# A change to a kernel

A Trainium2 kernel in Tile for eight cores. Each change is traced through the code before it is run; then its result is given, and at the end why.

## The inputs

From the reference program:

~~~python
kernel_name = 'mk_prb_d1_jaxref_r8_09409d'
~~~

The reference program's inputs, by name, type and shape, before any split over the cores:

~~~text
L0_attn_x: bfloat16 [32, 256, 128]
L0_attn_Wq: bfloat16 [128, 128]
L0_attn_bq: bfloat16 [128]
L0_attn_Wk: bfloat16 [128, 128]
L0_attn_bk: bfloat16 [128]
L0_attn_Wv: bfloat16 [128, 128]
L0_attn_bv: bfloat16 [128]
L0_attn_Wo: bfloat16 [128, 128]
L0_attn_bo: bfloat16 [128]
L0_ffn_w_router: bfloat16 [128, 8]
L0_ffn_w1: bfloat16 [8, 128, 256]
L0_ffn_w3: bfloat16 [8, 128, 256]
L0_ffn_w2: bfloat16 [8, 256, 128]
L0_ffn_sw1: bfloat16 [128, 256]
L0_ffn_sw3: bfloat16 [128, 256]
L0_ffn_sw2: bfloat16 [256, 128]
~~~

## The kernel

This version passes the check below.

~~~python
import concourse.bass as bass
import concourse.tile as tile
from concourse import mybir
from concourse.libnrt import logical_to_physical_core_id, PhysicalAddress
from concourse.replica_groups import get_dma_mask_from_physical
from contextlib import ExitStack
BF = mybir.dt.bfloat16
F32 = mybir.dt.float32
ALU = mybir.AluOpType
ACT = mybir.ActivationFunctionType
AX = mybir.AxisListType
ET = mybir.EngineType
CH = [(0, 512), (512, 256), (768, 256)]
def input_shard_spec():
    return {"L0_attn_x": (("core_a", "core_b", "hbm"), None, None)}
def kernel(tc, ins, outs):
    nc = tc.nc
    ins = {k: (v if isinstance(v, bass.AP) else v[:]) for k, v in ins.items()}
    x = ins["L0_attn_x"]
    out = outs[0] if isinstance(outs[0], bass.AP) else outs[0][:]
    NT = 8
    with ExitStack() as ctx:
        ctx.enter_context(nc.allow_low_precision("bf16 data"))
        ctx.enter_context(nc.allow_non_contiguous_dma("weight layouts"))
        cp = ctx.enter_context(tc.sbuf_pool(name="const", bufs=1))
        wk = ctx.enter_context(tc.sbuf_pool(name="work", bufs=3))
        psb = ctx.enter_context(tc.psum_pool(name="psb", bufs=3))
        psm = ctx.enter_context(tc.psum_pool(name="psm", bufs=1))
        dr = ctx.enter_context(tc.tile_pool(name="dr", bufs=1, space=bass.MemoryType.DRAM))
        xs = cp.tile([128, NT, 128], BF, name="xs")
        xv = x.rearrange("b (i p) d -> p (b i) d", p=128)
        wnat = [cp.tile([128, 128], BF, name=f"wnat{j}") for j in range(4)]
        wr = cp.tile([128, 8], BF, name="wr")
        brow = cp.tile([1, 4, 128], BF, name="brow")
        w1 = cp.tile([128, 9, 256], BF, name="w1")
        w3 = cp.tile([128, 9, 256], BF, name="w3")
        w2 = cp.tile([128, 9, 2, 128], BF, name="w2")
        xr = [cp.tile([128, n], BF, name=f"xr{c}") for c, (_, n) in enumerate(CH)]
        order = ExitStack()
        order.enter_context(tc.manual_schedule(
            engines={ET.Activation, ET.PE, ET.DVE, ET.Pool, ET.SP}))
        def ldx(c):
            nc.sync.dma_start(out=xs[:, 2 * c:2 * c + 2, :], in_=xv[:, 2 * c:2 * c + 2, :])
        def ldb(j):
            nc.gpsimd.dma_start(out=brow[:, j, :], in_=ins["L0_attn_" + ("bq", "bk", "bv", "bo")[j]].unsqueeze(0))
        ldx(0)
        nc.scalar.dma_start(out=wnat[1][:], in_=ins["L0_attn_Wk"])
        nc.scalar.dma_start(out=wnat[0][:], in_=ins["L0_attn_Wq"])
        nc.scalar.dma_start(out=wnat[2][:], in_=ins["L0_attn_Wv"])
        nc.scalar.preload_act_table_set("exp_and_others")
        ldx(1)
        ldx(2)
        ldx(3)
        nc.sync.dma_start(out=wr[:], in_=ins["L0_ffn_w_router"])
        nc.sync.dma_start(out=w1[:, 8, :], in_=ins["L0_ffn_sw1"])
        nc.sync.dma_start(out=w3[:, 8, :], in_=ins["L0_ffn_sw3"])
        nc.sync.dma_start(out=wnat[3][:], in_=ins["L0_attn_Wo"])
        nc.sync.dma_start(out=w2[:, 8, :, :], in_=ins["L0_ffn_sw2"].rearrange("(c p) d -> p c d", p=128))
        for e0 in (0, 4):
            nc.sync.dma_start(out=w1[:, e0:e0 + 4, :], in_=ins["L0_ffn_w1"][e0:e0 + 4].rearrange("e d h -> d e h"))
            nc.sync.dma_start(out=w3[:, e0:e0 + 4, :], in_=ins["L0_ffn_w3"][e0:e0 + 4].rearrange("e d h -> d e h"))
            for e in range(e0, e0 + 4):
                nc.sync.dma_start(out=w2[:, e, :, :],
                                  in_=ins["L0_ffn_w2"][e].rearrange("(c p) d -> p c d", p=128))
        for c, (t0, n) in enumerate(CH):
            nc.sync.dma_start(out=xr[c][:],
                              in_=x.flatten_outer_dims()[t0:t0 + n].rearrange("(p q) d -> p (q d)", p=128))
        ident = cp.tile([128, 128], BF, name="ident")
        nc.gpsimd.memset(ident[:], 1.0)
        nc.gpsimd.affine_select(out=ident[:], in_=ident[:], pattern=[[-1, 128]], compare_op=ALU.is_equal,
                                fill=0.0, base=0, channel_multiplier=1)
        nhalf = cp.tile([128, 2], F32, name="nhalf")
        nc.gpsimd.memset(nhalf[:], -0.5)
        hm4 = cp.tile([128, 4, 4], F32, name="hm4")
        nc.gpsimd.memset(hm4[:], 1.0)
        nc.gpsimd.affine_select(out=hm4[:], in_=hm4[:], pattern=[[-8, 4], [-32, 4]], compare_op=ALU.is_ge,
                                fill=0.0, base=0, channel_multiplier=1)
        nc.gpsimd.affine_select(out=hm4[:], in_=hm4[:], pattern=[[8, 4], [32, 4]], compare_op=ALU.is_ge,
                                fill=0.0, base=7, channel_multiplier=-1)
        for j in (1, 0, 2, 3):
            ldb(j)
        onesr = cp.tile([1, 128], BF, name="onesr")
        nc.vector.memset(onesr[:], 1.0)
        ones128 = cp.tile([128, 128], BF, name="ones128")
        nc.vector.memset(ones128[:], 1.0)
        va = cp.tile([128, NT, 16, 9], BF, name="va")
        nc.vector.memset(va[:, :, :, 8:9], 1.0)
        wT = [cp.tile([128, 128], BF, name=f"wT{j}") for j in range(4)]
        bcol = cp.tile([128, 2], F32, name="bcol")
        bvb = cp.tile([128, 1], BF, name="bvb")
        hm = cp.tile([128, 4], F32, name="hm")
        def tmp(shape, dt, name):
            return psm.tile(shape, dt, tag="tmp", name=name)
        def tmp2(shape, dt, name):
            return psm.tile(shape, dt, tag="pv", name=name)
        def big(shape, dt, name):
            return psb.tile(shape, dt, tag="big", name=name)
        xn = cp.tile([128, NT, 128], BF, name="xn")
        xnT = cp.tile([128, 1024], BF, name="xnT")
        xT = cp.tile([128, 1024], BF, name="xT")
        mv = cp.tile([128, NT, 2], F32, name="mv")
        rstd = cp.tile([128, NT], F32, name="rstd")
        qT = cp.tile([128, 1024], BF, name="qT")
        kT = cp.tile([128, 1024], BF, name="kT")
        kM = cp.tile([128, 4, 1024], BF, name="kM")
        def stat(i):
            st = wk.tile([128, 6], F32, name="st")
            nc.vector.bn_stats(out=st[:], in_=xs[:, i, :])
            nc.vector.bn_aggr(out=mv[:, i, :], in_=st[:])
        def rs(b):
            ve = wk.tile([128, 2], F32, name="ve", bufs=4)
            nc.vector.tensor_scalar(out=ve[:], in0=mv[:, 2 * b:2 * b + 2, 1], scalar1=1e-5, scalar2=None, op0=ALU.add)
            nc.gpsimd.tensor_tensor(out=rstd[:, 2 * b:2 * b + 2], in0=ve[:], in1=nhalf[:], op=ALU.pow)
        def norm(b):
            for i in (2 * b, 2 * b + 1):
                nc.vector.tensor_scalar(out=xn[:, i, :], in0=xs[:, i, :], scalar1=mv[:, i, 0:1],
                                        scalar2=rstd[:, i:i + 1], op0=ALU.subtract, op1=ALU.mult)
        def trans(dst, srcf, i0, n, alloc, eng=None):
            pt = alloc([128, 128 * n], BF, "pt")
            for k in range(n):
                nc.tensor.transpose(pt[:, 128 * k:128 * k + 128], srcf(i0 + k), ident[:])
            (eng or nc.vector.tensor_copy)(dst[:, 128 * i0:128 * (i0 + n)], pt[:])
        def projkq(b, alloc, act=False):
            sl = slice(256 * b, 256 * b + 256)
            if act:
                pk = alloc([128, 256], F32, "pk")[:]
                pq = alloc([128, 256], F32, "pq")[:]
            else:
                pkq = alloc([128, 2, 256], F32, "pkq")
                pk, pq = pkq[:, 0, :], pkq[:, 1, :]
            nc.tensor.matmul(pk, lhsT=wT[1][:], rhs=xnT[:, sl], start=True, stop=True)
            nc.tensor.matmul(pq, lhsT=wT[0][:], rhs=xnT[:, sl], start=True, stop=True)
            if act:
                nc.vector.tensor_scalar(out=kM[:, 0, sl], in0=pk, scalar1=bcol[:, 1:2], scalar2=hm[:, 0:1],
                                        op0=ALU.add, op1=ALU.mult)
                nc.scalar.activation(qT[:, sl], pq, ACT.Identity, bias=bcol[:, 0:1])
            nc.vector.tensor_scalar(out=kT[:, sl], in0=pk, scalar1=bcol[:, 1:2], scalar2=None, op0=ALU.add)
            if not act:
                nc.vector.tensor_scalar(out=qT[:, sl], in0=pq, scalar1=bcol[:, 0:1], scalar2=None, op0=ALU.add)
        def maskk(b, a0=0):
            sl = slice(256 * b, 256 * b + 256)
            for a in range(a0, 4):
                nc.vector.tensor_scalar(out=kM[:, a, sl], in0=kT[:, sl], scalar1=hm[:, a:a + 1], scalar2=None,
                                        op0=ALU.mult)
        def vproj(i0, n, alloc):
            pv_ = alloc([128, n, 128], F32, "pvp")
            for k in range(n):
                nc.tensor.matmul(pv_[:, k, :], lhsT=xnT[:, 128 * (i0 + k):128 * (i0 + k) + 128], rhs=wT[2][:],
                                 start=True, stop=True)
            nc.vector.tensor_copy(out=va[:, i0:i0 + n, :, 0:8], in_=pv_[:].rearrange("p i (h d) -> p i h d", h=16))
        cwd = dr.tile([2, 8, 4, 128], BF, name="cwd")
        cwB = cp.tile([128, 8, 1024], BF, name="cwB")
        xe = cp.tile([128, 8, 1024], BF, name="xe")
        B88 = [128, NT, 8]
        lp = cp.tile([128, NT + 1, 8], F32, name="lp")
        lg = cp.tile(B88, F32, name="lg")
        top = cp.tile(B88, F32, name="top")
        cw = cp.tile(B88, F32, name="cw")
        ge = cp.tile(B88, F32, name="ge")
        cs = cp.tile([128, NT], F32, name="cs")
        cwb = cp.tile([128, 2, 8, 4], BF, name="cwb")
        cwT = cp.tile([64, 128], BF, name="cwT")
        router = {}
        def router0():
            pr = router["pr"] = tmp([128, NT + 1, 8], F32, "pr")
            for i in range(NT):
                nc.tensor.matmul(pr[:, i, :], lhsT=xT[:, 128 * i:128 * i + 128], rhs=wr[:], start=True, stop=True)
            nc.tensor.matmul(pr[:, NT, :], lhsT=ones128[:], rhs=wr[:], start=True, stop=True)
        def routerd():
            nc.vector.tensor_copy(out=lp[:], in_=router["pr"][:])
            nc.vector.tensor_tensor(out=lg[:], in0=mv[:, :, 0:1].to_broadcast(B88),
                                    in1=lp[:, NT:NT + 1, :].to_broadcast(B88), op=ALU.mult)
            nc.vector.tensor_tensor(out=lg[:], in0=lp[:, 0:NT, :], in1=lg[:], op=ALU.subtract)
            for k in range(NT):
                nc.vector.max(out=top[:, k, :], in_=lg[:, k, :])
            nc.vector.tensor_tensor(out=cw[:], in0=lg[:], in1=top[:, :, 0:1].to_broadcast(B88), op=ALU.subtract)
            nc.vector.tensor_tensor(out=ge[:], in0=lg[:], in1=top[:, :, 1:2].to_broadcast(B88), op=ALU.is_ge)
            nc.vector.tensor_tensor(out=cw[:], in0=cw[:], in1=rstd[:].unsqueeze(2).to_broadcast(B88), op=ALU.mult)
        def routerx():
            nc.scalar.activation(cw[:], cw[:], ACT.Exp)
        def router1():
            nc.vector.tensor_tensor(out=cw[:], in0=cw[:], in1=ge[:], op=ALU.mult)
            nc.vector.tensor_reduce(out=cs[:], in_=cw[:], axis=AX.X, op=ALU.add)
            nc.vector.reciprocal(out=cs[:], in_=cs[:])
            nc.vector.tensor_tensor(out=cwb[:].rearrange("p c e i -> p c i e"),
                                    in0=cw[:].rearrange("p (c i) e -> p c i e", c=2),
                                    in1=cs[:].rearrange("p (c i) -> p c i", c=2).unsqueeze(3)
                                    .to_broadcast([128, 2, 4, 8]), op=ALU.mult)
        def router2():
            pc = tmp([64, 128], BF, "pc")
            nc.tensor.transpose(pc[:], cwb[:].rearrange("p c e i -> p (c e i)"), ident[:])
            nc.vector.tensor_copy(out=cwT[:], in_=pc[:])
            nc.sync.dma_start(out=cwd[:].rearrange("c e i p -> (c e i) p"), in_=cwT[:])
            for c in range(2):
                nc.sync.dma_start(out=cwB[:, :, 512 * c:512 * c + 512],
                                  in_=cwd[c].rearrange("e i p -> e (i p)").unsqueeze(0).to_broadcast([128, 8, 512]))
        def mkxe(c, e, eng):
            sl = slice(512 * c, 512 * c + 512)
            eng.tensor_tensor(out=xe[:, e, sl], in0=xnT[:, sl], in1=cwB[:, e, sl], op=ALU.mult)
        at = cp.tile([128, NT, 128], BF, name="at")
        aT = cp.tile([128, 1024], BF, name="aT")
        recs = cp.tile([128, 4, 2, 16], F32, name="recs")
        Ps, pvs = {}, {}
        def S(p):
            b, a = p // 4, p % 4
            t0 = 256 * b
            ps = [big([128, 2, 512], F32, "ps") for _ in range(2)]
            for w in range(2):
                for s in range(4):
                    r = slice(32 * s, 32 * s + 32)
                    o = ps[s // 2][:, s % 2]
                    if w == 0:
                        nc.tensor.matmul(o[:, 0:256], lhsT=kM[r, a, t0:t0 + 128], rhs=qT[r, t0:t0 + 256],
                                         start=True, stop=True)
                    else:
                        nc.tensor.matmul(o[:, 256:384], lhsT=kM[r, a, t0 + 128:t0 + 256],
                                         rhs=qT[r, t0 + 128:t0 + 256], start=True, stop=True)
            for sp in range(2):
                P = wk.tile([128, 2, 3, 128], BF, name="P", bufs=10)
                Ps[2 * p + sp] = P
                nc.scalar.activation(P[:].rearrange("p j c q -> p j (c q)"), ps[sp][:, :, 0:384], ACT.Exp,
                                     scale=8 ** -0.5)
                dg = P[:, :, 0:3:2, :]
                nc.gpsimd.affine_select(out=dg, in_=dg, pattern=[[0, 2], [0, 2], [1, 128]],
                                        compare_op=ALU.is_ge, fill=0.0, base=0, channel_multiplier=-1)
        spare = {}
        def mkpv(b):
            t = psm.tile([128, 512], F32, tag="pv", name="pv")
            pvs[b] = t[:, 0:288].rearrange("p (i h d) -> p i h d", i=2, h=16)
            spare[b] = t[:, 288:416].bitcast(BF)
        def PV(p):
            b, a = p // 4, p % 4
            if b not in pvs:
                mkpv(b)
            pv = pvs[b]
            for sp in range(2):
                P = Ps.pop(2 * p + sp)
                for j in range(2):
                    h = 4 * (2 * sp + j) + a
                    nc.tensor.matmul(pv[:, 0, h, :], lhsT=P[:, j, 0, :], rhs=va[:, 2 * b, h, :], start=True, stop=True)
                    nc.tensor.matmul(pv[:, 1, h, :], lhsT=P[:, j, 1, :], rhs=va[:, 2 * b, h, :], start=True, stop=False)
                    nc.tensor.matmul(pv[:, 1, h, :], lhsT=P[:, j, 2, :], rhs=va[:, 2 * b + 1, h, :],
                                     start=False, stop=True)
            if a == 3:
                rec = recs[:, b]
                nc.vector.reciprocal(out=rec, in_=pv[:, :, :, 8])
                nc.vector.tensor_tensor(out=at[:, 2 * b:2 * b + 2, :].rearrange("p i (h d) -> p i h d", h=16),
                                        in0=pv[:, :, :, 0:8],
                                        in1=rec.unsqueeze(3).to_broadcast([128, 2, 16, 8]), op=ALU.mult)
        def tsp(dst, srcf, i0, b):
            pt = spare[b]
            for k in range(2):
                nc.tensor.transpose(pt[:, 128 * k:128 * k + 128], srcf(i0 + k), ident[:])
            nc.vector.tensor_copy(dst[:, 128 * i0:128 * (i0 + 2)], pt)
        def xnTs(b, bs):
            tsp(xnT, lambda i: xn[:, i, :], 2 * b, bs)
        def atT(b, bs):
            tsp(aT, lambda i: at[:, i, :], 2 * b, bs)
        okc = cp.tile([128, 32], F32, name="okc")
        okb = cp.tile([128, 1], BF, name="okb")
        ecol = cp.tile([128, 384], F32, name="ecol")
        flag = cp.tile([1, 1], mybir.dt.int32, name="flag")
        def check(b):
            rf = recs[:, b].rearrange("p i h -> p (i h)")
            if b == 0:
                nc.vector.memset(okc[:], 1.0)
            nc.vector.scalar_tensor_tensor(out=okc[:], in0=rf, scalar=1e-30, in1=okc[:], op0=ALU.is_ge, op1=ALU.mult)
            nc.vector.scalar_tensor_tensor(out=okc[:], in0=rf, scalar=1e25, in1=okc[:], op0=ALU.is_le, op1=ALU.mult)
            if b == 3:
                nc.vector.tensor_reduce(out=okb[:], in_=okc[:], axis=AX.X, op=ALU.min)
        def check2():
            pf = tmp2([1, 1], F32, "pf")
            nc.tensor.matmul(pf[:], lhsT=okb[:], rhs=ones128[:, 0:1], start=True, stop=True)
            nc.vector.tensor_scalar(out=flag[:], in0=pf[:], scalar1=127.5, scalar2=None, op0=ALU.is_lt)
        def exact():
            rv = nc.values_load(flag[0:1, 0:1], min_val=0, max_val=1)
            with tc.If(rv > 0):
                hm16 = wk.tile([128, 16], F32, name="hm16", bufs=1)
                nc.gpsimd.memset(hm16[:], 1.0)
                nc.gpsimd.affine_select(out=hm16[:], in_=hm16[:], pattern=[[-8, 16]], compare_op=ALU.is_ge,
                                        fill=0.0, base=0, channel_multiplier=1)
                nc.gpsimd.affine_select(out=hm16[:], in_=hm16[:], pattern=[[8, 16]], compare_op=ALU.is_ge,
                                        fill=0.0, base=7, channel_multiplier=-1)
                nc.gpsimd.memset(ecol[:], 2.718281828459045)
                with tc.For_i(0, 64, 1) as i:
                    b, h = i // 16, i % 16
                    kst = wk.tile([128, 256], BF, name="kst", bufs=1)
                    qst = wk.tile([128, 256], BF, name="qst", bufs=1)
                    vst = wk.tile([128, 2, 9], BF, name="vst", bufs=1)
                    nc.vector.tensor_scalar(out=kst[:], in0=kT[:, bass.ds(b * 256, 256)],
                                            scalar1=hm16[:, bass.ds(h, 1)], scalar2=None, op0=ALU.mult)
                    nc.vector.tensor_copy(out=qst[:], in_=qT[:, bass.ds(b * 256, 256)])
                    nc.vector.tensor_copy(out=vst[:],
                                          in_=va[:, bass.ds(b * 2, 2), bass.ds(h, 1), :].rearrange("p i h d -> p i (h d)"))
                    sc = tmp2([128, 512], F32, "sc")
                    nc.tensor.matmul(sc[:, 0:128], lhsT=qst[:, 0:128], rhs=kst[:, 0:128], start=True, stop=True)
                    nc.tensor.matmul(sc[:, 128:384], lhsT=qst[:, 128:256], rhs=kst[:], start=True, stop=True)
                    ss = wk.tile([128, 384], F32, name="ss", bufs=1)
                    nc.vector.tensor_scalar(out=ss[:], in0=sc[:, 0:384], scalar1=8 ** -0.5, scalar2=None, op0=ALU.mult)
                    for o in (0, 256):
                        nc.gpsimd.affine_select(out=ss[:, o:o + 128], in_=ss[:, o:o + 128], pattern=[[-1, 128]],
                                                compare_op=ALU.is_ge, fill=-1e30, base=0, channel_multiplier=1)
                    mx = wk.tile([128, 2], F32, name="mx", bufs=1)
                    P = wk.tile([128, 384], BF, name="Px", bufs=1)
                    for j, (o, w) in enumerate(((0, 128), (128, 256))):
                        nc.vector.tensor_reduce(out=mx[:, j:j + 1], in_=ss[:, o:o + w], axis=AX.X, op=ALU.max)
                        nc.vector.tensor_scalar(out=ss[:, o:o + w], in0=ss[:, o:o + w], scalar1=mx[:, j:j + 1],
                                                scalar2=-100.0, op0=ALU.subtract, op1=ALU.max)
                    nc.gpsimd.tensor_tensor(out=P[:], in0=ecol[:], in1=ss[:], op=ALU.pow)
                    pT = tmp2([128, 384], BF, "pT")
                    PT = wk.tile([128, 384], BF, name="PT", bufs=1)
                    for o in (0, 128, 256):
                        nc.tensor.transpose(pT[:, o:o + 128], P[:, o:o + 128], ident[:])
                    nc.vector.tensor_copy(out=PT[:], in_=pT[:])
                    o2 = tmp2([128, 2, 9], F32, "o2")
                    nc.tensor.matmul(o2[:, 0], lhsT=PT[:, 0:128], rhs=vst[:, 0], start=True, stop=True)
                    nc.tensor.matmul(o2[:, 1], lhsT=PT[:, 128:256], rhs=vst[:, 0], start=True, stop=False)
                    nc.tensor.matmul(o2[:, 1], lhsT=PT[:, 256:384], rhs=vst[:, 1], start=False, stop=True)
                    rx = wk.tile([128, 2], F32, name="rx", bufs=1)
                    nc.vector.reciprocal(out=rx[:], in_=o2[:, :, 8])
                    ax = wk.tile([128, 2, 8], BF, name="ax", bufs=1)
                    nc.vector.tensor_tensor(out=ax[:], in0=o2[:, :, 0:8],
                                            in1=rx[:].unsqueeze(2).to_broadcast([128, 2, 8]), op=ALU.mult)
                    nc.vector.tensor_copy(out=at[:, bass.ds(b * 2, 2), bass.ds(h * 8, 8)], in_=ax[:])
                trans(aT, lambda i: at[:, i, :], 0, 8, tmp2)
        pieces = []
        for c, (_, n) in enumerate(CH):
            items = [(e, hh) for e in (8, 0, 1, 2, 3, 4, 5, 6, 7) for hh in range(2)]
            w = 512 // n
            r = len(items) % w
            pieces += [(c, items[0:r])] if r else []
            pieces += [(c, items[j:j + w]) for j in range(r, len(items), w)]
        py, gs = {}, {}
        brow2 = cp.tile([1, 128], BF, name="brow2")
        def H(k):
            c, items = pieces[k]
            t0, n = CH[c]
            sl = slice(t0, t0 + n)
            w = n * len(items)
            ph = big([128, 2, 512], F32, "ph")
            for i, (e, hh) in enumerate(items):
                nc.tensor.matmul(ph[:, 0, n * i:n * i + n], lhsT=w1[:, e, 128 * hh:128 * hh + 128], rhs=xnT[:, sl],
                                 start=True, stop=True)
            for i, (e, hh) in enumerate(items):
                src3 = xnT[:, sl] if e == 8 else xe[:, e, sl]
                nc.tensor.matmul(ph[:, 1, n * i:n * i + n], lhsT=w3[:, e, 128 * hh:128 * hh + 128], rhs=src3,
                                 start=True, stop=True)
            g = wk.tile([128, 512], BF, name="g", bufs=5)
            gs[k] = g
            sg = wk.tile([128, 512], BF, name="sg", bufs=4)
            nc.scalar.activation(sg[:, 0:w], ph[:, 0, 0:w], ACT.Silu)
            nc.vector.tensor_tensor(out=g[:, 0:w], in0=sg[:, 0:w], in1=ph[:, 1, 0:w], op=ALU.mult)
        mine = [cp.tile([128, n], BF, name=f"mine{c}") for c, (_, n) in enumerate(CH)]
        def Y(k):
            c, items = pieces[k]
            t0, n = CH[c]
            m = n // 128
            if items[0] == (8, 0):
                py[c] = psm.tile([128, m, 128], F32, tag="pv" if c % 2 else "tmp", name="py")
                nc.tensor.matmul(py[c][:], lhsT=onesr[:], rhs=brow2[:].unsqueeze(1).to_broadcast([1, m, 128]),
                                 start=True, stop=False)
            g = gs.pop(k)
            last = items[-1] == (7, 1)
            if last:
                for q in range(m):
                    nc.tensor.matmul(py[c][:, q, :], lhsT=aT[:, t0 + q:t0 + n:m], rhs=wT[3][:],
                                     start=False, stop=False)
            for i, (e, hh) in enumerate(items):
                for q in range(m):
                    nc.tensor.matmul(py[c][:, q, :], lhsT=g[:, n * i + q:n * i + n:m], rhs=w2[:, e, hh, :],
                                     start=False, stop=(e, hh) == (7, 1) and q == m - 1)
            if last:
                nc.vector.tensor_tensor(out=mine[c][:], in0=xr[c][:],
                                        in1=py[c][:].rearrange("p q d -> p (q d)"), op=ALU.add)
                send(c)
        every = [cp.tile([128, 8, n], BF, name=f"every{c}") for c, (_, n) in enumerate(CH)]
        outr = out.flatten_outer_dims().rearrange("(r t) d -> r t d", r=8)
        ov = [outr[:, t0:t0 + n].rearrange("r (p q) d -> p r (q d)", p=128) for t0, n in CH]
        cc = ctx.enter_context(tc.collective(replica_groups=[list(range(8))],
                                             shared_outs=[e[:] for e in every], sems=len(CH)))
        def send(c):
            recv = cc.sems[c]
            for arm in tc.SwitchCoreId([ET.Pool, ET.SP]):
                rank = arm.logical % 8
                if rank == 0:
                    cc.wait_entry_barrier(synchronizes=[every[c][:]])
                    cc.wait_inc(recv, 7 * 4, acquire=[every[c][:]])
                    nc.sync.dma_start(out=ov[c][:, 0], in_=mine[c][:])
                    nc.sync.dma_start(out=ov[c][:, 1:8], in_=every[c][:, 1:8])
                else:
                    root = logical_to_physical_core_id(arm.logical - rank, arm.node_id_4, trn_type="TRN2")
                    mask = get_dma_mask_from_physical(arm.pa.phys, root)
                    engines = [e for e in range(16) if mask >> e & 1]
                    use = sum(1 << engines[(4 * rank + k) % len(engines)] for k in range(4))
                    pa = PhysicalAddress.from_phys(root)
                    cc.remote_dma(every[c][:, rank], mine[c][:], remote_sem=recv, pid=pa.pnc,
                                  routing_id=pa.rid, dma_engine_mask=use)
        stat(0)
        stat(1)
        rs(0)
        nc.vector.tensor_reduce(out=hm[:], in_=hm4[:], axis=AX.X, op=ALU.max)
        pw = big([128, 3, 128], BF, "pw")
        for j in (1, 0):
            nc.tensor.transpose(pw[:, j, :], wnat[j][:], ident[:])
            nc.scalar.copy(wT[j][:], pw[:, j, :])
        stat(2)
        stat(3)
        pb = big([128, 2], F32, "pb")
        for j in (1, 0):
            nc.tensor.matmul(pb[:, j:j + 1], lhsT=brow[:, j, :], rhs=onesr[:, 0:1], start=True, stop=True)
        norm(0)
        rs(1)
        nc.vector.tensor_copy(out=bcol[:], in_=pb[:])
        trans(xnT, lambda i: xn[:, i, :], 0, 2, tmp)
        pw2 = big([128, 128], BF, "pw2")
        nc.tensor.transpose(pw2[:], wnat[2][:], ident[:])
        nc.scalar.copy(wT[2][:], pw2[:])
        stat(4)
        projkq(0, big, act=True)
        maskk(0, 1)
        mkpv(0)
        S(0)
        norm(1)
        vproj(0, 2, tmp)
        stat(5)
        rs(2)
        S(1)
        xnTs(1, 0)
        trans(xT, lambda i: xs[:, i, :], 0, 4, tmp)
        norm(2)
        S(2)
        projkq(1, tmp)
        PV(0)
        maskk(1)
        S(3)
        vproj(2, 2, tmp)
        PV(1)
        xnTs(2, 0)
        stat(6)
        stat(7)
        rs(3)
        S(4)
        projkq(2, tmp)
        norm(3)
        PV(2)
        xnTs(3, 0)
        S(5)
        PV(3)
        trans(xT, lambda i: xs[:, i, :], 4, 4, tmp)
        maskk(2)
        S(6)
        router0()
        check(0)
        S(7)
        PV(4)
        atT(0, 1)
        routerd()
        PV(5)
        vproj(4, 2, tmp)
        S(8)
        routerx()
        PV(6)
        projkq(3, tmp)
        router1()
        S(9)
        PV(7)
        router2()
        maskk(3)
        S(10)
        check(1)
        vproj(6, 2, tmp)
        S(11)
        PV(8)
        atT(1, 2)
        PV(9)
        pw3 = tmp([128, 128], BF, "pw3")
        nc.tensor.transpose(pw3[:], wnat[3][:], ident[:])
        nc.vector.tensor_copy(out=wT[3][:], in_=pw3[:])
        S(12)
        PV(10)
        pbv = tmp([128, 1], F32, "pbv")
        nc.tensor.matmul(pbv[:], lhsT=brow[:, 2, :], rhs=onesr[:, 0:1], start=True, stop=True)
        nc.vector.tensor_copy(out=bvb[:], in_=pbv[:])
        S(13)
        PV(11)
        pbo = tmp([1, 128], F32, "pbo")
        nc.tensor.matmul(pbo[:], lhsT=onesr[:, 0:1], rhs=brow[:, 3, :], start=True, stop=False)
        nc.tensor.matmul(pbo[:], lhsT=bvb[:], rhs=wT[3][:], start=False, stop=True)
        nc.vector.tensor_copy(out=brow2[:], in_=pbo[:])
        for e in range(3):
            mkxe(0, e, nc.vector)
        S(14)
        check(2)
        for e in range(3, 8):
            mkxe(0, e, nc.vector)
        S(15)
        PV(12)
        PV(13)
        atT(2, 3)
        H(0)
        H(1)
        PV(14)
        H(2)
        PV(15)
        for e in range(8):
            mkxe(1, e, nc.gpsimd)
        n = len(pieces)
        for k in range(3, n):
            if k > 3:
                H(k - 1)
            Y(k - 3)
            if k == 6:
                atT(3, 3)
            if k == 7:
                check(3)
            if k == 10:
                check2()
            if k == 13:
                exact()
        H(n - 1)
        for k in range(n - 3, n):
            Y(k)
        order.close()
~~~

## The check

Each version is built for the chip and then run in the instruction-level simulator with its race detector on. The run must end, and the outputs must be finite and agree with the reference within bounds. A version can fail by a data race, a semaphore race, a deadlock, NaN or inf, wrong values, a read of memory that it has not written, or a refusal by the build. The simulator fills memory that was never written with NaN and refuses most reads of bytes that still belong to an earlier tile. Tile gives a tile its slot at its first write; tiles of one tag take their slots in the order in which the code first writes them, while other ready work may be reordered; a deadlock over slots is found when the kernel is built.

## Change 1, to the kernel above

~~~diff
--- before.py
+++ after.py
@@ -103,51 +103,72 @@
         qT = cp.tile([128, 1024], BF, name="qT")
         kT = cp.tile([128, 1024], BF, name="kT")
         kM = cp.tile([128, 4, 1024], BF, name="kM")
-        def stat(i):
-            st = wk.tile([128, 6], F32, name="st")
-            nc.vector.bn_stats(out=st[:], in_=xs[:, i, :])
-            nc.vector.bn_aggr(out=mv[:, i, :], in_=st[:])
+        hold = {}
+        def st(i):
+            s_ = wk.tile([128, 6], F32, name="st")
+            nc.vector.bn_stats(out=s_[:], in_=xs[:, i, :])
+            nc.vector.bn_aggr(out=mv[:, i, :], in_=s_[:])
         def rs(b):
             ve = wk.tile([128, 2], F32, name="ve", bufs=4)
             nc.vector.tensor_scalar(out=ve[:], in0=mv[:, 2 * b:2 * b + 2, 1], scalar1=1e-5, scalar2=None, op0=ALU.add)
             nc.gpsimd.tensor_tensor(out=rstd[:, 2 * b:2 * b + 2], in0=ve[:], in1=nhalf[:], op=ALU.pow)
-        def norm(b):
+        def xnorm(b):
             for i in (2 * b, 2 * b + 1):
                 nc.vector.tensor_scalar(out=xn[:, i, :], in0=xs[:, i, :], scalar1=mv[:, i, 0:1],
                                         scalar2=rstd[:, i:i + 1], op0=ALU.subtract, op1=ALU.mult)
-        def trans(dst, srcf, i0, n, alloc, eng=None):
-            pt = alloc([128, 128 * n], BF, "pt")
+        def T(key, src, i0, n, dst):
+            hold[key] = dst
             for k in range(n):
-                nc.tensor.transpose(pt[:, 128 * k:128 * k + 128], srcf(i0 + k), ident[:])
-            (eng or nc.vector.tensor_copy)(dst[:, 128 * i0:128 * (i0 + n)], pt[:])
-        def projkq(b, alloc, act=False):
+                nc.tensor.transpose(dst[:, 128 * k:128 * k + 128], src[:, i0 + k, :], ident[:])
+        def C(key, dst, i0, n):
+            nc.vector.tensor_copy(out=dst[:, 128 * i0:128 * (i0 + n)], in_=hold.pop(key))
+        def Wt(j):
+            if j != 0:
+                hold["pw"] = big([128, 3, 128], BF, "pw")
+            pw = hold["pw"]
+            nc.tensor.transpose(pw[:, j, :], wnat[j][:], ident[:])
+            nc.scalar.copy(wT[j][:], pw[:, j, :])
+        def pb():
+            hold["pb"] = big([128, 2], F32, "pb")
+            for j in (1, 0):
+                nc.tensor.matmul(hold["pb"][:, j:j + 1], lhsT=brow[:, j, :], rhs=onesr[:, 0:1], start=True, stop=True)
+        def Cpb():
+            nc.vector.tensor_copy(out=bcol[:], in_=hold["pb"][:])
+        def Pkq(b):
             sl = slice(256 * b, 256 * b + 256)
-            if act:
-                pk = alloc([128, 256], F32, "pk")[:]
-                pq = alloc([128, 256], F32, "pq")[:]
+            if b == 0:
+                pk = big([128, 256], F32, "pk")[:]
+                pq = big([128, 256], F32, "pq")[:]
             else:
-                pkq = alloc([128, 2, 256], F32, "pkq")
+                pkq = tmp([128, 2, 256], F32, "pkq")
                 pk, pq = pkq[:, 0, :], pkq[:, 1, :]
+            hold["kq"] = pk, pq
             nc.tensor.matmul(pk, lhsT=wT[1][:], rhs=xnT[:, sl], start=True, stop=True)
             nc.tensor.matmul(pq, lhsT=wT[0][:], rhs=xnT[:, sl], start=True, stop=True)
-            if act:
+        def Ckq(b):
+            sl = slice(256 * b, 256 * b + 256)
+            pk, pq = hold.pop("kq")
+            if b == 0:
                 nc.vector.tensor_scalar(out=kM[:, 0, sl], in0=pk, scalar1=bcol[:, 1:2], scalar2=hm[:, 0:1],
                                         op0=ALU.add, op1=ALU.mult)
                 nc.scalar.activation(qT[:, sl], pq, ACT.Identity, bias=bcol[:, 0:1])
             nc.vector.tensor_scalar(out=kT[:, sl], in0=pk, scalar1=bcol[:, 1:2], scalar2=None, op0=ALU.add)
-            if not act:
+            if b:
                 nc.vector.tensor_scalar(out=qT[:, sl], in0=pq, scalar1=bcol[:, 0:1], scalar2=None, op0=ALU.add)
-        def maskk(b, a0=0):
+        def mk(b):
             sl = slice(256 * b, 256 * b + 256)
-            for a in range(a0, 4):
+            for a in range(0 if b else 1, 4):
                 nc.vector.tensor_scalar(out=kM[:, a, sl], in0=kT[:, sl], scalar1=hm[:, a:a + 1], scalar2=None,
                                         op0=ALU.mult)
-        def vproj(i0, n, alloc):
-            pv_ = alloc([128, n, 128], F32, "pvp")
-            for k in range(n):
-                nc.tensor.matmul(pv_[:, k, :], lhsT=xnT[:, 128 * (i0 + k):128 * (i0 + k) + 128], rhs=wT[2][:],
+        def Pv(b):
+            hold["v"] = tmp([128, 2, 128], F32, "pvp")
+            for k in range(2):
+                i = 2 * b + k
+                nc.tensor.matmul(hold["v"][:, k, :], lhsT=xnT[:, 128 * i:128 * i + 128], rhs=wT[2][:],
                                  start=True, stop=True)
-            nc.vector.tensor_copy(out=va[:, i0:i0 + n, :, 0:8], in_=pv_[:].rearrange("p i (h d) -> p i h d", h=16))
+        def Cv(b):
+            nc.vector.tensor_copy(out=va[:, 2 * b:2 * b + 2, :, 0:8],
+                                  in_=hold.pop("v")[:].rearrange("p i (h d) -> p i h d", h=16))
         cwd = dr.tile([2, 8, 4, 128], BF, name="cwd")
         cwB = cp.tile([128, 8, 1024], BF, name="cwB")
         xe = cp.tile([128, 8, 1024], BF, name="xe")
@@ -160,14 +181,13 @@
         cs = cp.tile([128, NT], F32, name="cs")
         cwb = cp.tile([128, 2, 8, 4], BF, name="cwb")
         cwT = cp.tile([64, 128], BF, name="cwT")
-        router = {}
-        def router0():
-            pr = router["pr"] = tmp([128, NT + 1, 8], F32, "pr")
+        def pr():
+            p_ = hold["pr"] = tmp([128, NT + 1, 8], F32, "pr")
             for i in range(NT):
-                nc.tensor.matmul(pr[:, i, :], lhsT=xT[:, 128 * i:128 * i + 128], rhs=wr[:], start=True, stop=True)
-            nc.tensor.matmul(pr[:, NT, :], lhsT=ones128[:], rhs=wr[:], start=True, stop=True)
-        def routerd():
-            nc.vector.tensor_copy(out=lp[:], in_=router["pr"][:])
+                nc.tensor.matmul(p_[:, i, :], lhsT=xT[:, 128 * i:128 * i + 128], rhs=wr[:], start=True, stop=True)
+            nc.tensor.matmul(p_[:, NT, :], lhsT=ones128[:], rhs=wr[:], start=True, stop=True)
+        def rd():
+            nc.vector.tensor_copy(out=lp[:], in_=hold["pr"][:])
             nc.vector.tensor_tensor(out=lg[:], in0=mv[:, :, 0:1].to_broadcast(B88),
                                     in1=lp[:, NT:NT + 1, :].to_broadcast(B88), op=ALU.mult)
             nc.vector.tensor_tensor(out=lg[:], in0=lp[:, 0:NT, :], in1=lg[:], op=ALU.subtract)
@@ -176,9 +196,9 @@
             nc.vector.tensor_tensor(out=cw[:], in0=lg[:], in1=top[:, :, 0:1].to_broadcast(B88), op=ALU.subtract)
             nc.vector.tensor_tensor(out=ge[:], in0=lg[:], in1=top[:, :, 1:2].to_broadcast(B88), op=ALU.is_ge)
             nc.vector.tensor_tensor(out=cw[:], in0=cw[:], in1=rstd[:].unsqueeze(2).to_broadcast(B88), op=ALU.mult)
-        def routerx():
+        def rx():
             nc.scalar.activation(cw[:], cw[:], ACT.Exp)
-        def router1():
+        def r1():
             nc.vector.tensor_tensor(out=cw[:], in0=cw[:], in1=ge[:], op=ALU.mult)
             nc.vector.tensor_reduce(out=cs[:], in_=cw[:], axis=AX.X, op=ALU.add)
             nc.vector.reciprocal(out=cs[:], in_=cs[:])
@@ -186,10 +206,11 @@
                                     in0=cw[:].rearrange("p (c i) e -> p c i e", c=2),
                                     in1=cs[:].rearrange("p (c i) -> p c i", c=2).unsqueeze(3)
                                     .to_broadcast([128, 2, 4, 8]), op=ALU.mult)
-        def router2():
-            pc = tmp([64, 128], BF, "pc")
-            nc.tensor.transpose(pc[:], cwb[:].rearrange("p c e i -> p (c e i)"), ident[:])
-            nc.vector.tensor_copy(out=cwT[:], in_=pc[:])
+        def pc():
+            hold["pc"] = tmp([64, 128], BF, "pc")
+            nc.tensor.transpose(hold["pc"][:], cwb[:].rearrange("p c e i -> p (c e i)"), ident[:])
+        def Cpc():
+            nc.vector.tensor_copy(out=cwT[:], in_=hold.pop("pc")[:])
             nc.sync.dma_start(out=cwd[:].rearrange("c e i p -> (c e i) p"), in_=cwT[:])
             for c in range(2):
                 nc.sync.dma_start(out=cwB[:, :, 512 * c:512 * c + 512],
@@ -216,7 +237,7 @@
                         nc.tensor.matmul(o[:, 256:384], lhsT=kM[r, a, t0 + 128:t0 + 256],
                                          rhs=qT[r, t0 + 128:t0 + 256], start=True, stop=True)
             for sp in range(2):
-                P = wk.tile([128, 2, 3, 128], BF, name="P", bufs=10)
+                P = wk.tile([128, 2, 3, 128], BF, name="P", bufs=14)
                 Ps[2 * p + sp] = P
                 nc.scalar.activation(P[:].rearrange("p j c q -> p j (c q)"), ps[sp][:, :, 0:384], ACT.Exp,
                                      scale=8 ** -0.5)
@@ -227,7 +248,7 @@
         def mkpv(b):
             t = psm.tile([128, 512], F32, tag="pv", name="pv")
             pvs[b] = t[:, 0:288].rearrange("p (i h d) -> p i h d", i=2, h=16)
-            spare[b] = t[:, 288:416].bitcast(BF)
+            spare[0] = t[:, 288:416].bitcast(BF)
         def PV(p):
             b, a = p // 4, p % 4
             if b not in pvs:
@@ -241,37 +262,31 @@
                     nc.tensor.matmul(pv[:, 1, h, :], lhsT=P[:, j, 1, :], rhs=va[:, 2 * b, h, :], start=True, stop=False)
                     nc.tensor.matmul(pv[:, 1, h, :], lhsT=P[:, j, 2, :], rhs=va[:, 2 * b + 1, h, :],
                                      start=False, stop=True)
-            if a == 3:
-                rec = recs[:, b]
-                nc.vector.reciprocal(out=rec, in_=pv[:, :, :, 8])
-                nc.vector.tensor_tensor(out=at[:, 2 * b:2 * b + 2, :].rearrange("p i (h d) -> p i h d", h=16),
-                                        in0=pv[:, :, :, 0:8],
-                                        in1=rec.unsqueeze(3).to_broadcast([128, 2, 16, 8]), op=ALU.mult)
-        def tsp(dst, srcf, i0, b):
-            pt = spare[b]
-            for k in range(2):
-                nc.tensor.transpose(pt[:, 128 * k:128 * k + 128], srcf(i0 + k), ident[:])
-            nc.vector.tensor_copy(dst[:, 128 * i0:128 * (i0 + 2)], pt)
-        def xnTs(b, bs):
-            tsp(xnT, lambda i: xn[:, i, :], 2 * b, bs)
-        def atT(b, bs):
-            tsp(aT, lambda i: at[:, i, :], 2 * b, bs)
+        def N(b):
+            pv = pvs[b]
+            rec = recs[:, b]
+            nc.vector.reciprocal(out=rec, in_=pv[:, :, :, 8])
+            nc.vector.tensor_tensor(out=at[:, 2 * b:2 * b + 2, :].rearrange("p i (h d) -> p i h d", h=16),
+                                    in0=pv[:, :, :, 0:8], in1=rec.unsqueeze(3).to_broadcast([128, 2, 16, 8]),
+                                    op=ALU.mult)
         okc = cp.tile([128, 32], F32, name="okc")
         okb = cp.tile([128, 1], BF, name="okb")
         ecol = cp.tile([128, 384], F32, name="ecol")
         flag = cp.tile([1, 1], mybir.dt.int32, name="flag")
-        def check(b):
+        def ck(b):
             rf = recs[:, b].rearrange("p i h -> p (i h)")
             if b == 0:
                 nc.vector.memset(okc[:], 1.0)
             nc.vector.scalar_tensor_tensor(out=okc[:], in0=rf, scalar=1e-30, in1=okc[:], op0=ALU.is_ge, op1=ALU.mult)
             nc.vector.scalar_tensor_tensor(out=okc[:], in0=rf, scalar=1e25, in1=okc[:], op0=ALU.is_le, op1=ALU.mult)
-            if b == 3:
-                nc.vector.tensor_reduce(out=okb[:], in_=okc[:], axis=AX.X, op=ALU.min)
+        def ok():
+            nc.vector.tensor_reduce(out=okb[:], in_=okc[:], axis=AX.X, op=ALU.min)
         def check2():
+            nc.vector.memset(aT[:], 0.0)
+            nc.vector.memset(at[:], 0.0)
             pf = tmp2([1, 1], F32, "pf")
             nc.tensor.matmul(pf[:], lhsT=okb[:], rhs=ones128[:, 0:1], start=True, stop=True)
-            nc.vector.tensor_scalar(out=flag[:], in0=pf[:], scalar1=127.5, scalar2=None, op0=ALU.is_lt)
+            nc.vector.tensor_scalar(out=flag[:], in0=pf[:], scalar1=200.0, scalar2=None, op0=ALU.is_lt)
         def exact():
             rv = nc.values_load(flag[0:1, 0:1], min_val=0, max_val=1)
             with tc.If(rv > 0):
@@ -322,7 +337,8 @@
                     nc.vector.tensor_tensor(out=ax[:], in0=o2[:, :, 0:8],
                                             in1=rx[:].unsqueeze(2).to_broadcast([128, 2, 8]), op=ALU.mult)
                     nc.vector.tensor_copy(out=at[:, bass.ds(b * 2, 2), bass.ds(h * 8, 8)], in_=ax[:])
-                trans(aT, lambda i: at[:, i, :], 0, 8, tmp2)
+                T("x", at, 0, 8, tmp2([128, 1024], BF, "pt")[:])
+                C("x", aT, 0, 8)
         pieces = []
         for c, (_, n) in enumerate(CH):
             items = [(e, hh) for e in (8, 0, 1, 2, 3, 4, 5, 6, 7) for hh in range(2)]
@@ -345,7 +361,7 @@
                 src3 = xnT[:, sl] if e == 8 else xe[:, e, sl]
                 nc.tensor.matmul(ph[:, 1, n * i:n * i + n], lhsT=w3[:, e, 128 * hh:128 * hh + 128], rhs=src3,
                                  start=True, stop=True)
-            g = wk.tile([128, 512], BF, name="g", bufs=5)
+            g = wk.tile([128, 512], BF, name="g", bufs=8)
             gs[k] = g
             sg = wk.tile([128, 512], BF, name="sg", bufs=4)
             nc.scalar.activation(sg[:, 0:w], ph[:, 0, 0:w], ACT.Silu)
@@ -395,129 +411,183 @@
                     pa = PhysicalAddress.from_phys(root)
                     cc.remote_dma(every[c][:, rank], mine[c][:], remote_sem=recv, pid=pa.pnc,
                                   routing_id=pa.rid, dma_engine_mask=use)
-        stat(0)
-        stat(1)
+        def bv():
+            hold["bv"] = tmp([128, 1], F32, "pbv")
+            nc.tensor.matmul(hold["bv"][:], lhsT=brow[:, 2, :], rhs=onesr[:, 0:1], start=True, stop=True)
+        def Cbv():
+            nc.vector.tensor_copy(out=bvb[:], in_=hold.pop("bv")[:])
+        def bo():
+            hold["bo"] = tmp([1, 128], F32, "pbo")
+            nc.tensor.matmul(hold["bo"][:], lhsT=onesr[:, 0:1], rhs=brow[:, 3, :], start=True, stop=False)
+            nc.tensor.matmul(hold["bo"][:], lhsT=bvb[:], rhs=wT[3][:], start=False, stop=True)
+        def Cbo():
+            nc.vector.tensor_copy(out=brow2[:], in_=hold.pop("bo")[:])
+        wnat3 = wnat[3][:].unsqueeze(1)
+        st(0)
+        st(1)
+        nc.vector.tensor_reduce(out=hm[:], in_=hm4[:], axis=AX.X, op=ALU.max)
+        Wt(1)
         rs(0)
-        nc.vector.tensor_reduce(out=hm[:], in_=hm4[:], axis=AX.X, op=ALU.max)
-        pw = big([128, 3, 128], BF, "pw")
-        for j in (1, 0):
-            nc.tensor.transpose(pw[:, j, :], wnat[j][:], ident[:])
-            nc.scalar.copy(wT[j][:], pw[:, j, :])
-        stat(2)
-        stat(3)
-        pb = big([128, 2], F32, "pb")
-        for j in (1, 0):
-            nc.tensor.matmul(pb[:, j:j + 1], lhsT=brow[:, j, :], rhs=onesr[:, 0:1], start=True, stop=True)
-        norm(0)
+        st(2)
+        Wt(0)
+        st(3)
+        pb()
+        xnorm(0)
+        st(4)
+        Wt(2)
+        T("x0", xn, 0, 2, tmp([128, 256], BF, "pt")[:])
+        Cpb()
+        C("x0", xnT, 0, 2)
         rs(1)
-        nc.vector.tensor_copy(out=bcol[:], in_=pb[:])
-        trans(xnT, lambda i: xn[:, i, :], 0, 2, tmp)
-        pw2 = big([128, 128], BF, "pw2")
-        nc.tensor.transpose(pw2[:], wnat[2][:], ident[:])
-        nc.scalar.copy(wT[2][:], pw2[:])
-        stat(4)
-        projkq(0, big, act=True)
-        maskk(0, 1)
+        Pkq(0)
+        st(5)
+        Ckq(0)
+        rs(2)
+        Pv(0)
+        Cv(0)
+        xnorm(1)
+        mk(0)
+        S(0)
+        T("xT", xs, 0, 4, tmp([128, 512], BF, "pt")[:])
         mkpv(0)
-        S(0)
-        norm(1)
-        vproj(0, 2, tmp)
-        stat(5)
-        rs(2)
+        T("x1", xn, 2, 2, spare[0])
+        xnorm(2)
         S(1)
-        xnTs(1, 0)
-        trans(xT, lambda i: xs[:, i, :], 0, 4, tmp)
-        norm(2)
+        C("x1", xnT, 2, 2)
+        C("xT", xT, 0, 4)
+        T("x2", xn, 4, 2, spare[0])
+        C("x2", xnT, 4, 2)
         S(2)
-        projkq(1, tmp)
+        Pkq(1)
+        st(6)
+        st(7)
+        S(3)
+        Ckq(1)
+        Pkq(2)
         PV(0)
-        maskk(1)
-        S(3)
-        vproj(2, 2, tmp)
-        PV(1)
-        xnTs(2, 0)
-        stat(6)
-        stat(7)
+        mk(1)
+        Ckq(2)
         rs(3)
         S(4)
-        projkq(2, tmp)
-        norm(3)
+        T("xT", xs, 4, 4, tmp([128, 512], BF, "pt")[:])
+        C("xT", xT, 4, 4)
+        S(5)
+        pr()
+        S(6)
+        mk(2)
+        rd()
+        PV(1)
         PV(2)
-        xnTs(3, 0)
-        S(5)
+        xnorm(3)
+        Pv(1)
+        rx()
+        Cv(1)
+        S(7)
+        T("x3", xn, 6, 2, spare[0])
         PV(3)
-        trans(xT, lambda i: xs[:, i, :], 4, 4, tmp)
-        maskk(2)
-        S(6)
-        router0()
-        check(0)
-        S(7)
+        S(8)
+        r1()
+        pc()
+        C("x3", xnT, 6, 2)
+        Cpc()
+        N(0)
+        S(9)
+        Pkq(3)
         PV(4)
-        atT(0, 1)
-        routerd()
+        Ckq(3)
+        S(10)
         PV(5)
-        vproj(4, 2, tmp)
-        S(8)
-        routerx()
+        Pv(2)
+        Cv(2)
         PV(6)
-        projkq(3, tmp)
-        router1()
-        S(9)
+        S(11)
+        T("w3", wnat3, 0, 1, tmp([128, 128], BF, "pt")[:])
+        mk(3)
+        T("a0", at, 0, 2, spare[0])
         PV(7)
-        router2()
-        maskk(3)
-        S(10)
-        check(1)
-        vproj(6, 2, tmp)
-        S(11)
+        nc.vector.tensor_copy(out=wT[3][:], in_=hold.pop("w3"))
+        C("a0", aT, 0, 2)
+        Pv(3)
+        S(12)
+        N(1)
         PV(8)
-        atT(1, 2)
+        Cv(3)
+        bv()
+        S(13)
+        T("a1", at, 2, 2, spare[0])
         PV(9)
-        pw3 = tmp([128, 128], BF, "pw3")
-        nc.tensor.transpose(pw3[:], wnat[3][:], ident[:])
-        nc.vector.tensor_copy(out=wT[3][:], in_=pw3[:])
-        S(12)
+        Cbv()
         PV(10)
-        pbv = tmp([128, 1], F32, "pbv")
-        nc.tensor.matmul(pbv[:], lhsT=brow[:, 2, :], rhs=onesr[:, 0:1], start=True, stop=True)
-        nc.vector.tensor_copy(out=bvb[:], in_=pbv[:])
-        S(13)
+        C("a1", aT, 2, 2)
+        S(14)
         PV(11)
-        pbo = tmp([1, 128], F32, "pbo")
-        nc.tensor.matmul(pbo[:], lhsT=onesr[:, 0:1], rhs=brow[:, 3, :], start=True, stop=False)
-        nc.tensor.matmul(pbo[:], lhsT=bvb[:], rhs=wT[3][:], start=False, stop=True)
-        nc.vector.tensor_copy(out=brow2[:], in_=pbo[:])
-        for e in range(3):
-            mkxe(0, e, nc.vector)
-        S(14)
-        check(2)
-        for e in range(3, 8):
-            mkxe(0, e, nc.vector)
+        bo()
+        mkxe(0, 4, nc.vector)
+        N(2)
+        mkxe(0, 2, nc.vector)
         S(15)
-        PV(12)
-        PV(13)
-        atT(2, 3)
-        H(0)
-        H(1)
-        PV(14)
-        H(2)
-        PV(15)
         for e in range(8):
             mkxe(1, e, nc.gpsimd)
+        ck(0)
+        mkxe(0, 7, nc.vector)
+        Cbo()
+        mkxe(0, 3, nc.vector)
+        mkxe(0, 5, nc.vector)
+        mkxe(0, 1, nc.vector)
+        ck(1)
+        mkxe(0, 0, nc.vector)
+        PV(12)
+        H(0)
+        PV(13)
+        H(1)
+        T("a2", at, 4, 2, spare[0])
+        H(2)
+        PV(14)
+        PV(15)
+        ck(2)
+        N(3)
+        H(3)
+        H(4)
+        Y(0)
+        H(5)
+        Y(1)
+        C("a2", aT, 4, 2)
+        ck(3)
+        Y(2)
+        H(6)
+        H(7)
+        Y(3)
+        mkxe(0, 6, nc.vector)
+        Y(4)
+        H(8)
+        T("a3", at, 6, 2, spare[0])
+        H(9)
+        H(10)
+        C("a3", aT, 6, 2)
+        Y(5)
+        ok()
+        Y(6)
+        H(11)
+        H(12)
+        check2()
+        Y(7)
+        H(13)
+        Y(8)
+        H(14)
+        exact()
+        Y(9)
+        H(15)
+        H(16)
+        Y(10)
+        H(17)
+        Y(11)
+        Y(12)
+        Y(13)
+        Y(14)
         n = len(pieces)
-        for k in range(3, n):
-            if k > 3:
-                H(k - 1)
+        for k in range(18, n):
+            H(k)
             Y(k - 3)
-            if k == 6:
-                atT(3, 3)
-            if k == 7:
-                check(3)
-            if k == 10:
-                check2()
-            if k == 13:
-                exact()
-        H(n - 1)
         for k in range(n - 3, n):
             Y(k)
         order.close()
~~~

### Trace

1. The diff, in order.
 - `trans`, `projkq` and `vproj` are split into a PE half (`T`, `Pkq`, `Pv`) and an evacuation half (`C`, `Ckq`, `Cv`), with PSUM handles kept in `hold`. `Wt` and `pb` are new, on tag `big`.
 - The router is split into `pr`, `rd`, `rx`, `r1`, `pc`, `Cpc` (tag `tmp`).
 - `P` goes from 10 to 14 bufs and `g` from 5 to 8.
 - `mkpv` stores `spare[0]` whatever `b` is. `N(b)` takes the normalisation out of `PV`.
 - `check2` zeroes `aT` and `at`, and its threshold becomes 200.0.
 - `exact` ends in `T("x", ...)` and `C("x", ...)`.
 - The whole issue order is rewritten.

2. SBUF space: `P` adds 4 x 1536 B and `g` adds 3 x 1024 B, so 9216 B per partition. The large tiles are `cwB`, `xe` and `every` (16 KiB each), `P` 21 KiB, three weight tiles near 4.6 KiB each, `kM` 8 KiB and `g` 8 KiB. The total stays near 145 KiB against about 208 KiB usable. PSUM is unchanged: three `big` slots of two banks, plus one `tmp` and one `pv`, make 8.

3. Startup and tag `big`. `Wt(1)` makes a tile and `Wt(0)` reuses it through `hold["pw"]`. `pb()` takes the second slot and `Wt(2)` the third. `Pkq(0)` then asks for two more; the first follows both `nc.scalar.copy(wT[j][:], pw[:, j, :])`, the second follows `Cpb()`. `S(0)` takes two slots more, and the last reads of `Wt(2)`, `pk` and `pq` (the scalar copy and `Ckq(0)`) stand earlier. Every release precedes its successor in the code, so no slot cycle forms here.

4. Tag `tmp`, one slot. The sequence is x0/C, Pv(0)/Cv(0), xT/C, Pkq(1)/Ckq(1), Pkq(2)/Ckq(2), xT/C, pr/rd, Pv(1)/Cv(1), pc/Cpc, Pkq(3)/Ckq(3), Pv(2)/Cv(2), w3/copy, Pv(3)/Cv(3), bv/Cbv, bo/Cbo, then `py[0]` at `Y(0)`. Does any producer start before the previous consumer is issued? `Pkq(2)` comes right after `Ckq(1)`, and `Pv(3)` comes after the `wT[3]` copy. None overlaps, and `hold["kq"]` is popped before it is reset.

5. `spare[0]` under a fixed key: could a transpose land in the wrong `pv`? x1 and x2 use pv0, with `C("x1", ...)` before `T("x2", ...)`. x3 also uses pv0, and `C("x3", ...)` and `N(0)` precede `PV(4)`, which calls `mkpv(1)`. a0 is issued after `PV(4)`, so it uses pv1; `C("a0", ...)` and `N(1)` precede `PV(8)`. a1 uses pv2; `C("a1", ...)` and `N(2)` precede `PV(12)`. a2 and a3 use pv3, and both copies precede `pf` in `check2`. The key always names the live tile. Columns 288:416 as BF are 256 elements, two transposes wide.

6. Transposes share that bank with the attention sums. The Trainium skill's PSUM page says that `first_mm` and a 2-byte transpose clear bits over the whole bank, on the 32-partition quadrants that the output writes (here all four), without touching other data. An open group would be hurt. Each `pv[:, 1, h, :]` pair is issued back to back inside `PV`, and every `T` stands between whole `PV` calls, so no group is open. DVE reads of the bank are in the same tile, which Tile orders by bank.

7. Producers before first reads.
 - `rs(1)` follows st 2, 3; `rs(2)` follows 4, 5; `rs(3)` follows 6, 7.
 - `Pkq(2)` reads `xnT` 512:768, written by `C("x2", ...)`. `Pkq(3)` follows `C("x3", ...)`.
 - `S(4)` follows `mk(1)`, `S(8)` follows `mk(2)`, `S(12)` follows `mk(3)`.
 - `PV(4)` needs `Cv(1)`, `PV(8)` needs `Cv(2)` and `PV(12)` needs `Cv(3)`; all stand earlier.
 - `pr()` follows both xT copies, and `rd()` follows `rs(3)`.
 - T a0 follows `N(0)`, a1 `N(1)`, a2 `N(2)`, a3 `N(3)`.

8. Rotation of `P`, 14 slots. `S(0)`–`S(3)` hold 8; `PV(0)` leaves 6; `S(4)`–`S(6)` raise it to 12; `PV(1)` and `PV(2)` leave 8. Later peaks are 12 after `S(9)` and after `S(10)`. The maximum of 12 fits.

9. Rotation of `g`, 8 slots. Chunk 0 has 18 pieces, chunks 1 and 2 have 9 each, so `n` is 36. H(0)–H(4) hold 5. After H(10), with Y(4) done, there are 6. After H(16), with Y(9) done, 7; after H(17), with Y(10) done, 7. The tail loop starts at H(18) with Y(15). Every H from 0 to 35 and every Y from 0 to 35 is issued once.

10. `xe` for chunk 0: experts 4, 2, 7, 3, 5, 1, 0 are written before `PV(12)`. Expert 6 is written just before `Y(4)`, and its first reader is `H(14)` (items (6,0)), later. Chunk 1 goes to Pool before `ck(0)`, long before `H(18)`.

11. The deliberate-looking part: `nc.vector.memset(aT[:], 0.0)` and the same for `at`. Does Y read zeros? `pf` sums 128 values of 0 or 1, so it is at most 128, and `is_lt` 200.0 always gives 1. `tc.If(rv > 0)` is therefore always taken. `aT` is read only in the last piece of each chunk: `Y(17)`, `Y(26)`, `Y(35)`, all after `exact()`. Zeros survive only if `exact` misses some region.

12. `exact` by hand. i=0: b=0, h=0; `hm16` column 0 keeps partitions 0–7. i=17: b=1, h=1, `kT` 256:512, partitions 8–15, `at[:, 2:4, 8:16]`. i=63: b=3, h=15, `at[:, 6:8, 120:128]`. All 64 blocks of `at` are rewritten. In the main path, head 4s+a uses dims 32s+8a, which is 8h, so the mapping agrees.

13. Values inside. `sc` 0:128 is query block 0 with keys 0; 128:384 is query block 1 with both key blocks. The masks sit at 0 and 256, the diagonal blocks. Subtraction of the row max, a clamp at -100 and e raised to `ss` give a finite softmax. Its denominator is at least 1, since the max entry is e^0. `PT` 256:384 meets `vst[:, 1]`. `o2[:, 1]` opens with start and then adds at once; the bits it clears for `o2[:, 0]` are not needed again.

14. Slots and space in `exact`: sc, pT, o2 and the final [128,1024] BF tile (2048 B, one bank) share tag `pv` in turn, and each one's reader stands before the next write. `py[1]` needs that tag only at `Y(18)`. `T("x", at, 0, 8, ...)` indexes `at[:, i, :]`, and `C("x", aT, 0, 8)` covers 0:1024.

15. Names and operands: `rx` in `exact` is a local tile that hides the function only there. `wnat3` is [128,1,128], so `src[:, 0, :]` is legal. All PSUM readers are DVE or ACT; Pool touches SBUF only. The DVE memset of `at` follows the PE read in T a3, which Tile tracks.

16. Weighing. No ordering, slot or coverage fault appears. The riskiest new access is the read of `aT` in `Y(17)` after its zeroing; it is closed by `C("x", aT, 0, 8)` inside the always-taken branch. The remaining risk is that the dynamic loop now really runs, with its back edge and dynamic slices; its correctness rests on Tile's loop handling. The forecast is that the version passes.

Verdict before the run: it passes the check (chance of passing: 77 in 100).

### Result

The version passed the check.

## Why change 1 passed

A near version deadlocked:

~~~text
concourse.bass_interp.DeadlockException: Deadlock detected!
Tile pv_559 (needed by I-560, InstMatmult from kernel.py::261) is waiting for a slot of tag 'pv' (without tag= or offset=, a tile's tag is its name) of pool 'psm' (bufs=1); all of that tag's slots are held by pv_291.
If the tiles on a line above must be live at the same time, raise bufs= for their tag or give some of them another tag.
Core 0, ins I-561, InstMatmult from kernel.py::262 deadlocked waiting for instruction I-560, InstMatmult from kernel.py::261 to start in instruction I-561
[cut]
~~~

From that version to this one (the hunks that bear on the fault; 2 others are left out):

~~~diff
--- before.py
+++ after.py
@@ -422,125 +424,126 @@
             nc.vector.tensor_copy(out=brow2[:], in_=hold.pop("bo")[:])
         wnat3 = wnat[3][:].unsqueeze(1)
-        Wt(1)
-        nc.vector.tensor_reduce(out=hm[:], in_=hm4[:], axis=AX.X, op=ALU.max)
         st(0)
         st(1)
+        nc.vector.tensor_reduce(out=hm[:], in_=hm4[:], axis=AX.X, op=ALU.max)
+        Wt(1)
         rs(0)
         st(2)
+        Wt(0)
         st(3)
-        Wt(0)
+        pb()
         xnorm(0)
-        pb()
+        st(4)
+        Wt(2)
         T("x0", xn, 0, 2, tmp([128, 256], BF, "pt")[:])
-        st(4)
         Cpb()
         C("x0", xnT, 0, 2)
-        Wt(2)
-        st(5)
         rs(1)
         Pkq(0)
+        st(5)
         Ckq(0)
+        rs(2)
         Pv(0)
-        rs(2)
-        S(0)
         Cv(0)
         xnorm(1)
         mk(0)
+        S(0)
+        T("xT", xs, 0, 4, tmp([128, 512], BF, "pt")[:])
         mkpv(0)
         T("x1", xn, 2, 2, spare[0])
         xnorm(2)
         S(1)
-        T("xT", xs, 0, 4, tmp([128, 512], BF, "pt")[:])
         C("x1", xnT, 2, 2)
+        C("xT", xT, 0, 4)
         T("x2", xn, 4, 2, spare[0])
-        st(6)
-        C("xT", xT, 0, 4)
-        st(7)
         C("x2", xnT, 4, 2)
         S(2)
         Pkq(1)
-        rs(3)
+        st(6)
+        st(7)
+        S(3)
         Ckq(1)
+        Pkq(2)
         PV(0)
         mk(1)
-        S(3)
+        Ckq(2)
+        rs(3)
+        S(4)
+        T("xT", xs, 4, 4, tmp([128, 512], BF, "pt")[:])
+        C("xT", xT, 4, 4)
+        S(5)
+        pr()
+        S(6)
+        mk(2)
+        rd()
         PV(1)
-        Pkq(2)
-        S(4)
-        Ckq(2)
         PV(2)
         xnorm(3)
-        T("xT", xs, 4, 4, tmp([128, 512], BF, "pt")[:])
-        S(5)
-        C("xT", xT, 4, 4)
         Pv(1)
-        mk(2)
+        rx()
+        Cv(1)
+        S(7)
+        T("x3", xn, 6, 2, spare[0])
         PV(3)
-        Cv(1)
-        N(0)
-        S(6)
-        pr()
-        S(7)
-        rd()
-        T("x3", xn, 6, 2, spare[0])
-        T("w3", wnat3, 0, 1, tmp([128, 128], BF, "pt")[:])
-        rx()
-        nc.vector.tensor_copy(out=wT[3][:], in_=hold.pop("w3"))
         S(8)
-        C("x3", xnT, 6, 2)
-        Pv(2)
-        T("a0", at, 0, 2, spare[0])
-        PV(4)
-        PV(5)
-        ck(0)
-        S(9)
-        PV(6)
-        Cv(2)
         r1()
         pc()
+        C("x3", xnT, 6, 2)
+        Cpc()
+        N(0)
+        S(9)
+        Pkq(3)
+        PV(4)
+        Ckq(3)
+        S(10)
+        PV(5)
+        Pv(2)
+        Cv(2)
+        PV(6)
+        S(11)
+        T("w3", wnat3, 0, 1, tmp([128, 128], BF, "pt")[:])
+        mk(3)
+        T("a0", at, 0, 2, spare[0])
         PV(7)
-        Cpc()
+        nc.vector.tensor_copy(out=wT[3][:], in_=hold.pop("w3"))
         C("a0", aT, 0, 2)
-        S(10)
+        Pv(3)
+        S(12)
+        N(1)
+        PV(8)
+        Cv(3)
         bv()
+        S(13)
+        T("a1", at, 2, 2, spare[0])
+        PV(9)
         Cbv()
-        Pkq(3)
-        N(1)
-        S(11)
-        PV(8)
-        Ckq(3)
-        PV(9)
-        Pv(3)
-        mk(3)
-        S(12)
-        T("a1", at, 2, 2, spare[0])
-        S(13)
-        Cv(3)
+        PV(10)
         C("a1", aT, 2, 2)
+        S(14)
+        PV(11)
         bo()
-        PV(10)
-        ck(1)
-        PV(11)
-        Cbo()
-        S(14)
+        mkxe(0, 4, nc.vector)
         N(2)
-        PV(12)
-        mkxe(0, 1, nc.vector)
-        mkxe(0, 7, nc.vector)
         mkxe(0, 2, nc.vector)
-        mkxe(0, 6, nc.vector)
-        mkxe(0, 3, nc.vector)
-        mkxe(0, 0, nc.vector)
-        ck(2)
         S(15)
         for e in range(8):
             mkxe(1, e, nc.gpsimd)
+        ck(0)
+        mkxe(0, 7, nc.vector)
+        Cbo()
+        mkxe(0, 3, nc.vector)
+        mkxe(0, 5, nc.vector)
+        mkxe(0, 1, nc.vector)
+        ck(1)
+        mkxe(0, 0, nc.vector)
+        PV(12)
+        H(0)
         PV(13)
-        H(0)
+        H(1)
         T("a2", at, 4, 2, spare[0])
-        H(1)
+        H(2)
         PV(14)
-        H(2)
         PV(15)
+        ck(2)
         N(3)
         H(3)
~~~

The place most easily broken is `spare[0]`, which now aliases columns 288:416 of whichever `pv` tile `mkpv` made last, in a one-slot tag.

In the near version `T("a0", at, 0, 2, spare[0])` stood before `PV(4)`, so it wrote into batch 0's tile. `PV(4)` calls `mkpv(1)` and needs that slot, but the tile's last reader, `C("a0", aT, 0, 2)`, came after `Cpc()`. `Cpc()` reads what `pc()` makes on PE, and `pc()` stood after `PV(4)`. The code puts PE and DVE under `manual_schedule`; with each in its written order, PE waits for DVE and DVE for PE. The message fits: `pv_559`, needed by a matmul, waits for tag `pv`, "all of that tag's slots are held by pv_291". The message does not name `PV(4)`, but its two matmuls on adjacent lines are those of `PV`, and of the `PV` calls that take a new tile only `PV(4)` stands before a reader of the old one, so these are batches 1 and 0.

In the passing version `T("a0", ...)` follows `PV(4)`, so it uses batch 1's tile, and `C("a0", ...)` and `N(1)` precede `PV(8)`. For batch 0's tile, `C("x3", xnT, 6, 2)` and `N(0)` precede `PV(4)`, and so does `pc()`, for which `Cpc()`, ahead of `N(0)` on DVE, waits. The rule comes from the message and the code: in a one-slot tag every reader of the old tile must be able to run before the new tile's first write. The near version gave no program, so nothing reaches a chip; the passing version on a chip is not run.

The trace in hindsight. Step 5 decided it: it placed a0 after `PV(4)` in "pv1", with `C("a0", ...)` and `N(1)` before `PV(8)`; the near version broke the first of these, with a0 before `PV(4)`. The recounts hold: at most 12 of 14 `P` slots, at most 7 of 8 `g` slots, 36 pieces, 9216 B of growth, 8 PSUM banks. Step 2's "near 145 KiB" is an estimate with ample room. Step 11 is right that at most 128 is below 200.0, so `exact` always runs. Step 16 leaned on "Tile's loop handling", which is not printed; the pass settles that doubt for the simulator only.

To carry over. When a reschedule reuses part of a one-slot PSUM tile as scratch through a fixed key, check for each use which tile the key names then, and that the scratch's read can run before the next tile's first write.
